# A change to a kernel

A Trainium2 kernel in Tile for eight cores. Each change is traced through the code before it is run; then its result is given, and at the end why.

## The inputs

From the reference program:

~~~python
kernel_name = 'mk_macaron_d1_jaxref_r8_a8f6b9'
_drawn_inputs = setup_float32
def setup_float32(seed: int=0):
    np.random.seed(seed)
    _w = jnp.asarray
    def _L0_attn_setup():
        import jax, jax.numpy as jnp
        import numpy as np
        B, L = (2, 512)
        D_MODEL, D_INNER, D_STATE, D_CONV, DT_RANK = (128, 256, 16, 4, 64)
        EPS = 1e-05
        key = jax.random.key(0)
        ks = jax.random.split(key, 8)
        s = lambda k, shape, scale=0.02: jax.random.normal(k, shape, jnp.float32) * scale
        A_init = jnp.tile(jnp.arange(1, D_STATE + 1, dtype=jnp.float32), (D_INNER, 1))
        return {'x': jax.random.normal(ks[0], (B, L, D_MODEL), jnp.float32), 'W_in': s(ks[1], (D_MODEL, 2 * D_INNER)), 'conv_w': s(ks[2], (D_INNER, D_CONV), 0.2), 'conv_b': jnp.zeros((D_INNER,), jnp.float32), 'W_x': s(ks[3], (D_INNER, DT_RANK + 2 * D_STATE)), 'W_dt': s(ks[4], (DT_RANK, D_INNER), 0.1), 'b_dt': jnp.full((D_INNER,), -4.6, jnp.float32), 'A_log': jnp.log(A_init), 'D_skip': jnp.ones((D_INNER,), jnp.float32), 'W_out': s(ks[5], (D_INNER, D_MODEL)), 'ln_g': jnp.ones((D_MODEL,), jnp.float32), 'ln_b': jnp.zeros((D_MODEL,), jnp.float32)}
    _L0_attn_in = _L0_attn_setup()
    def _L0_ffn_setup():
        import jax, jax.numpy as jnp
        import numpy as np
        B, S, DIM, FFN, E = (4, 256, 128, 512, 8)
        key = jax.random.key(0)
        k0, k1, k2, k3 = jax.random.split(key, 4)
        scale = 0.02
        return {'hidden_states': jax.random.normal(k0, (B, S, DIM), jnp.float32), 'router_w': jax.random.normal(k1, (DIM, E), jnp.float32) * scale, 'router_b': jnp.zeros((E,), jnp.float32), 'w1': jax.random.normal(k2, (E, DIM, 2 * FFN), jnp.float32) * scale, 'w2': jax.random.normal(k3, (E, FFN, DIM), jnp.float32) * scale}
    _L0_ffn_in = _L0_ffn_setup()
    _d = {'L0_attn_x': _L0_attn_in['x'], 'L0_attn_W_in': _L0_attn_in['W_in'], 'L0_attn_conv_w': _L0_attn_in['conv_w'], 'L0_attn_conv_b': _L0_attn_in['conv_b'], 'L0_attn_W_x': _L0_attn_in['W_x'], 'L0_attn_W_dt': _L0_attn_in['W_dt'], 'L0_attn_b_dt': _L0_attn_in['b_dt'], 'L0_attn_A_log': _L0_attn_in['A_log'], 'L0_attn_D_skip': _L0_attn_in['D_skip'], 'L0_attn_W_out': _L0_attn_in['W_out'], 'L0_attn_ln_g': _L0_attn_in['ln_g'], 'L0_attn_ln_b': _L0_attn_in['ln_b'], 'L0_ffn_router_w': _L0_ffn_in['router_w'], 'L0_ffn_router_b': _L0_ffn_in['router_b'], 'L0_ffn_w1': _L0_ffn_in['w1'], 'L0_ffn_w2': _L0_ffn_in['w2']}
    _x0 = _d['L0_attn_x']
    _d['L0_attn_x'] = jax.random.normal(jax.random.fold_in(jax.random.key(0), 1), (2, 1024, 128), dtype=_x0.dtype)
    del _x0
    return _d
def setup_float32(seed=0):
    import zlib
    import numpy as np
    out = dict(_drawn_inputs(seed))
    spreads = {'L0_attn_conv_b': (0.0, 0.1),
     'L0_attn_b_dt': (-4.599999904632568, 0.6),
     'L0_attn_D_skip': (1.0, 0.2),
     'L0_attn_ln_g': (1.0, 0.2),
     'L0_attn_ln_b': (0.0, 0.1),
     'L0_ffn_router_b': (0.0, 0.8)}
    factors = {'L0_attn_W_x': 8.0,
     'L0_attn_W_dt': 8.0,
     'L0_attn_A_log': 8.0,
     'L0_ffn_router_w': 8.0,
     'L0_ffn_w1': 8.0,
     'L0_ffn_w2': 8.0}
    for name, (base, spread) in spreads.items():
        noise = np.random.default_rng([zlib.crc32(name.encode()), seed]).standard_normal(out[name].shape)
        drawn = base * np.exp(spread * noise) if base else spread * noise
        out[name] = jnp.asarray(drawn.astype(out[name].dtype))
    for name, factor in factors.items():
        out[name] = (out[name] * factor).astype(out[name].dtype)
    return out
def setup_inputs():
    return {k: jnp.asarray(v).astype(jnp.bfloat16) for k, v in setup_float32(0).items()}
~~~

## The kernel

This version passes the check below.

~~~python
import concourse.bass as bass
from concourse import mybir
from concourse.libnrt import (
    PhysicalAddress,
    get_dma_mask_from_physical,
    logical_to_physical_core_id,
)
from concourse.kernels.custom_comms.operand import DstId, remote_transfer
F32 = mybir.dt.float32
F16 = mybir.dt.float16
BF = mybir.dt.bfloat16
U32 = mybir.dt.uint32
I32 = mybir.dt.int32
ACTF = mybir.ActivationFunctionType
ALU = mybir.AluOpType
POOL = mybir.EngineType.Pool
PEE = mybir.EngineType.PE
P = 128
T = 256
NE = 8
S = 16
SH = 8
BL = 64
NOV = 3
NB = NE + NOV
SLOTS = NB * BL
NG = NE // 2 + NOV
ENG = 16
RM = 12582912.0
ACTE = mybir.EngineType.Activation
DVEE = mybir.EngineType.DVE
def input_shard_spec():
    return {
        "L0_attn_x": ("core_a", ("core_b", "hbm"), None),
        "L0_attn_A_log": (("core_b", "hbm"), None),
    }
def phys_of(arm, rank):
    base = arm.logical - arm.logical % 8
    return logical_to_physical_core_id(base + rank, arm.node_id_4, trn_type="TRN2")
def engines(ps, pds, per):
    taken, out = 0, []
    for pd in pds:
        free = get_dma_mask_from_physical(ps, pd) & ~taken
        mine = [e for e in range(ENG) if free >> e & 1][:per]
        assert len(mine) == per
        m = sum(1 << e for e in mine)
        taken |= m
        out.append(m)
    return out
def send(tcc, arm, moves, sem, per):
    ps = arm.pa.phys
    pds = [phys_of(arm, r) for r, _, _ in moves]
    masks = engines(ps, pds, per)
    tr = []
    for (r, src, dst), pd, m in zip(moves, pds, masks):
        pa = PhysicalAddress.from_phys(pd)
        tr.append(
            remote_transfer(
                dst_ids=[DstId(rid=pa.rid, pnc=pa.pnc)],
                dma_engine_mask=m,
                remote_sem=sem.sem,
                src=src,
                dst=dst,
            )
        )
    tcc.remote_dma_fused(tr)
def kernel(tc, ins, outs):
    nc = tc.nc
    with (
        tc.tile_pool(name="sb", bufs=1) as sb,
        tc.tile_pool(name="rot", bufs=3) as rot,
        tc.tile_pool(name="dr", bufs=1, space=bass.MemoryType.DRAM) as dr,
        tc.manual_schedule(engines={ACTE, POOL, PEE, DVEE}),
    ):
        build(tc, nc, ins, outs, sb, rot, dr)
def build(tc, nc, ins, outs, sb, rot, dr):
    V, A, G, PE, SP = nc.vector, nc.scalar, nc.gpsimd, nc.tensor, nc.sync
    full = lambda t: t[tuple(slice(None) for _ in t.shape)]
    g = lambda k: full(ins["L0_attn_" + k])
    r = lambda k: full(ins["L0_ffn_" + k])
    out = full(outs[0])
    def st(name, shape, dt=F16):
        return sb.tile(shape, dt, name=name)
    def psum(name):
        return tc.tile_pool(name=name, bufs=1, space=bass.MemoryType.PSUM)
    def mm(o, l, x, a=True, z=True):
        PE.matmul(o, lhsT=l, rhs=x, start=a, stop=z)
    LNEXP = "natural_log_exp_and_others"
    x_sb = st("x_sb", [P, 2, P], BF)
    SP.dma_start(out=x_sb[:], in_=g("x")[0].rearrange("(p j) d -> p j d", j=2))
    rw = st("rw", [P, NE], BF)
    A.dma_start(out=rw[:], in_=r("router_w"))
    rb = st("rb", [P, NE], BF)
    A.dma_start(out=rb[:], in_=r("router_b").partition_broadcast(P))
    A.preload_act_table_set(LNEXP)
    w1 = st("w1", [P, NE, 1024], BF)
    w2 = st("w2", [P, NE, 4, P], BF)
    for e in range(0, NE, 2):
        SP.dma_start(out=w1[:, e:e + 2, :], in_=r("w1")[e:e + 2].rearrange("e p f -> p e f"))
    for e in range(0, NE, 2):
        SP.dma_start(out=w2[:, e:e + 2], in_=r("w2")[e:e + 2].rearrange("e (p k) d -> p e k d", k=4))
    w_in = st("w_in", [P, 512], BF)
    SP.dma_start(out=w_in[:], in_=g("W_in"))
    cw = st("cw", [P, 256, 4], BF)
    SP.dma_start(out=cw[:], in_=g("conv_w").partition_broadcast(P))
    w_x = st("w_x", [P, 2, 96], BF)
    SP.dma_start(out=w_x[:], in_=g("W_x").rearrange("(h p) c -> p h c", p=P))
    w_dt = st("w_dt", [64, 256], BF)
    SP.dma_start(out=w_dt[:], in_=g("W_dt"))
    a_log = st("a_log", [P, SH], BF)
    for hf in range(2):
        SP.dma_start(out=a_log[hf * 64:(hf + 1) * 64, :], in_=g("A_log")[:, hf * SH:(hf + 1) * SH])
    w_out = st("w_out", [P, 2, P], BF)
    SP.dma_start(out=w_out[:], in_=g("W_out").rearrange("(h p) c -> p h c", p=P))
    vecs = st("vecs", [2, 3, P], BF)
    for i, k in enumerate(("conv_b", "b_dt", "D_skip")):
        SP.dma_start(out=vecs[:, i, :], in_=g(k).rearrange("(h p) -> h p", p=P))
    ln_g = st("ln_g", [P, P], BF)
    SP.dma_start(out=ln_g[:], in_=g("ln_g").partition_broadcast(P))
    ln_b = st("ln_b", [P, P], BF)
    SP.dma_start(out=ln_b[:], in_=g("ln_b").partition_broadcast(P))
    imprecise = dict(allow_small_or_imprecise_dtypes=True)
    ones16 = st("ones16", [P, P])
    V.memset(ones16[:], 1.0)
    fill = st("fill", [P, 256])
    V.memset(fill[:], 0.0)
    eps = st("eps", [P, 1], F32)
    V.memset(eps[:], 1e-5)
    nrm8 = st("nrm8", [P, NE], F32)
    V.memset(nrm8[:], -RM)
    id16 = st("id16", [P, P])
    G.affine_select(out=id16[:], in_=ones16[:], pattern=[[-1, P]], compare_op=ALU.is_equal,
                    fill=0.0, base=0, channel_multiplier=1)
    dconst = st("dconst", [P, NE], F32)
    G.iota(dconst[:], pattern=[[-BL, NE]], base=NE * BL - BL, channel_multiplier=0, **imprecise)
    V.tensor_scalar(dconst[:], dconst[:], BL * RM, None, ALU.add)
    U16 = st("U16", [P, P])
    G.affine_select(out=U16[:], in_=ones16[:], pattern=[[1, P]], compare_op=ALU.is_gt,
                    fill=0.0, base=0, channel_multiplier=-1)
    iota8 = st("iota8", [P, NE], U32)
    G.iota(iota8[:], pattern=[[1, NE]], base=0, channel_multiplier=0)
    e64 = st("e64", [P, 2, NE])
    G.iota(e64[:, 0, :], pattern=[[BL, NE]], base=0, channel_multiplier=0, **imprecise)
    G.memset(e64[:, 1, :], -BL / 2)
    G.affine_select(out=e64[:], in_=e64[:], pattern=[[0, 2], [0, NE]], compare_op=ALU.is_equal,
                    fill=0.0, base=0, channel_multiplier=1)
    iotaS = st("iotaS", [P, SLOTS])
    G.iota(iotaS[:], pattern=[[1, SLOTS]], base=0, channel_multiplier=0, **imprecise)
    iota3 = st("iota3", [1, NOV], F32)
    G.iota(iota3[:], pattern=[[1, NOV]], base=0, channel_multiplier=0, **imprecise)
    slotp = st("slotp", [P, NG], F32)
    G.iota(slotp[:, 0:4], pattern=[[P, 4]], base=0, channel_multiplier=1, **imprecise)
    G.iota(slotp[:, 4:NG], pattern=[[BL, NOV]], base=NE * BL, channel_multiplier=1, **imprecise)
    ysb = st("ysb", [P, NG, P])
    V.memset(ysb[:, 4:NG, :], 0.0)
    rcs = st("rcs", [P, 1, NE], F32)
    halo = st("halo", [2, 2, 2, P])
    dtA = st("dtA", [P, 4, T], F32)
    UA = st("UA", [P, 4, 2, 64])
    BA = st("BA", [P, 4, 2, S])
    CA = dr.tile([S, 4, T], F16, name="CA")
    Y = st("Y", [P, 2, T])
    fin = st("fin", [P, 8, 2, P], BF)
    V.memset(halo[:], 0.0)
    V.memset(fin[:], 0.0)
    def warm(us, tile_):
        for _ in range(int(us * 3.5)):
            mm(tile_[:, 0:256], ones16[:], fill[:])
    def rstd(mv, tag, sd=False):
        rs = rot.tile([P, 2, 2], F32, name="rs" + tag)
        A.activation(rs[:, 0, :], mv[:, :, 1], ACTF.Ln, bias=eps[:])
        if sd:
            A.activation(rs[:, 1, :], rs[:, 0, :], ACTF.Exp, scale=0.5)
        A.activation(rs[:, 0, :], rs[:, 0, :], ACTF.Exp, scale=-0.5)
        return rs[:, 0, :], rs[:, 1, :]
    def stats(src, tag, mid=(None, None)):
        sb_ = rot.tile([P, 2, 6], F32, name="st" + tag)
        mv = rot.tile([P, 2, 2], F32, name="mv" + tag)
        for j in range(2):
            V.bn_stats(sb_[:, j, :], src(j))
            if mid[j]:
                mid[j]()
        for j in range(2):
            V.bn_aggr(mv[:, j, :], sb_[:, j, :])
        return mv
    def ffn(*args, **kw):
        with psum("psf") as ps:
            ffn_body(ps, *args, **kw)
    def ffn_body(ps, parts, src, res, dst, tag, xdt, mid=(None, None)):
        def bank():
            return ps.tile([P, 512], F32, name="q" + tag, bufs=6)
        def acc():
            return ps.tile([P, 512], F32, name="acc" + tag, bufs=2)
        first = tag == "1"
        np_ = len(parts)
        xT = rot.tile([P, np_, T], xdt, name="xT" + tag, bufs=1)
        pts = [bank() for _ in parts]
        warm(1.6 if first else 1.4, pts[0])
        if first:
            pr = acc()
            mm(pr[:, 0:NE], ones16[:], rw[:])
        mv = stats(src, "f", mid)
        for part, pt in zip(parts, pts):
            for j in range(2):
                mm(pt[:, j * P:(j + 1) * P], part[:, j, :], id16[:])
        for i in range(np_ - 1):
            A.copy(xT[:, i, :], pts[i][:, 0:T])
        rs, sd = rstd(mv, "f", True)
        if first:
            V.tensor_copy(rcs[:, 0, :], pr[:, 0:NE])
        kk = rot.tile([P, 2, NE], F32, name="kk")
        kb = rot.tile([P, 2, NE], F32, name="kb")
        V.tensor_tensor(out=kk[:], in0=rcs[:].to_broadcast([P, 2, NE]), in1=mv[:, :, 0:1].to_broadcast([P, 2, NE]), op=ALU.mult)
        V.tensor_copy(xT[:, np_ - 1, :], pts[-1][:, 0:T])
        V.tensor_tensor(out=kb[:], in0=rb[:].unsqueeze(1).to_broadcast([P, 2, NE]), in1=sd.unsqueeze(2).to_broadcast([P, 2, NE]), op=ALU.mult)
        V.tensor_tensor(out=kk[:], in0=kb[:], in1=kk[:], op=ALU.subtract)
        pl = acc()
        warm(0.3, pl)
        for j in range(2):
            for i in range(np_):
                mm(pl[:, j * NE:(j + 1) * NE], xT[:, i, j * P:(j + 1) * P], rw[:], i == 0, i == np_ - 1)
        lg = rot.tile([P, 2, NE], F32, name="lg")
        V.tensor_tensor(out=lg[:], in0=pl[:, 0:2 * NE].rearrange("p (j e) -> p j e", j=2), in1=kk[:], op=ALU.add)
        mx = rot.tile([P, 2, 8], F32, name="mx")
        mi = rot.tile([P, 2, 8], U32, name="mi")
        oh = rot.tile([P, 2, NE], F16, name="oh")
        for j in range(2):
            V.max(mx[:, j, :], lg[:, j, :])
        for j in range(2):
            V.max_index(mi[:, j, :], mx[:, j, :], lg[:, j, :])
        V.tensor_tensor(out=oh[:], in0=iota8[:].unsqueeze(1).to_broadcast([P, 2, NE]),
                        in1=mi[:, :, 0:1].to_broadcast([P, 2, NE]), op=ALU.is_equal)
        pk = acc()
        cs = pk[:, 0:2 * NE].rearrange("p (j e) -> p j e", j=2)
        cq = pk[:, 2 * NE:4 * NE].rearrange("p (j e) -> p j e", j=2)
        cnt = pk[:, 4 * NE:5 * NE]
        warm(0.8, pk)
        mm(cnt, ones16[:], e64[:, 1, :], True, False)
        mm(cnt, ones16[:], oh[:, 0, :], False, False)
        mm(cnt, ones16[:], oh[:, 1, :], False, True)
        for tgt, base in ((cs, False), (cq, True)):
            for j in range(2):
                if base:
                    mm(tgt[:, j, :], ones16[:], e64[:, 0, :], True, False)
                if j:
                    mm(tgt[:, j, :], ones16[:], oh[:, 0, :], not base, False)
                mm(tgt[:, j, :], U16[:], oh[:, j, :], not base and not j, True)
        nmr = rot.tile([P, 2], F32, name="nmr")
        nmx = rot.tile([P, 2], F32, name="nmx")
        V.scalar_tensor_tensor(out=nmr[:], in0=mv[:, :, 0], scalar=-1.0, in1=rs, op0=ALU.mult, op1=ALU.mult)
        V.scalar_tensor_tensor(out=nmx[:], in0=mx[:, :, 0], scalar=-1.0, in1=rs, op0=ALU.mult, op1=ALU.mult)
        xn = rot.tile([P, 2, P], F16, name="xn")
        for j in range(2):
            A.activation(xn[:, j, :], src(j), ACTF.Identity, bias=nmr[:, j:j + 1], scale=rs[:, j:j + 1])
        ex = rot.tile([P, 2, NE], F32, name="ex")
        sm = rot.tile([P, 2], F32, name="sm")
        mp = rot.tile([P, 2], F32, name="mp")
        for j in range(2):
            A.activation(ex[:, j, :], lg[:, j, :], ACTF.Exp, bias=nmx[:, j:j + 1], scale=rs[:, j:j + 1], accum_out=sm[:, j:j + 1])
        A.preload_act_table_set("silu_and_others")
        ov = rot.tile([P, NE], F32, name="ov")
        inc = rot.tile([P, NE], F32, name="inc")
        dd = rot.tile([P, NE], F32, name="dd")
        V.tensor_scalar(ov[:], cnt, (1.0 - 1e-3) / BL, RM, ALU.mult, ALU.add)
        V.tensor_tensor_scan(out=inc[:], data0=nrm8[:], data1=ov[:], initial=0.0, op0=ALU.add, op1=ALU.add)
        V.scalar_tensor_tensor(out=dd[:], in0=ov[:], scalar=float(-BL), in1=dconst[:], op0=ALU.mult, op1=ALU.add)
        V.scalar_tensor_tensor(out=dd[:], in0=inc[:], scalar=float(BL), in1=dd[:], op0=ALU.mult, op1=ALU.add)
        gq = rot.tile([P, 2, NE], F32, name="gq")
        V.scalar_tensor_tensor(out=gq[:], in0=cs, scalar=float(BL), in1=dd[:].unsqueeze(1).to_broadcast([P, 2, NE]),
                               op0=ALU.is_ge, op1=ALU.mult)
        V.tensor_tensor(out=gq[:], in0=cq, in1=gq[:], op=ALU.add)
        V.tensor_tensor(out=gq[:], in0=gq[:], in1=oh[:], op=ALU.mult)
        pos = rot.tile([P, 2], F32, name="pos")
        V.reduce_sum(pos[:], gq[:], axis=mybir.AxisListType.X)
        OH = rot.tile([P, 2, SLOTS], F16, name="OH", bufs=1)
        cuts = ((0, 256), (256, SLOTS))
        for lo, hi in cuts:
            for j in range(2):
                V.tensor_scalar(OH[:, j, lo:hi], iotaS[:, lo:hi], pos[:, j:j + 1], None, ALU.is_equal)
        p16 = rot.tile([P, 2], F16, name="p16")
        A.copy(p16[:], pos[:])
        xs = rot.tile([P, SLOTS], F16, name="xs", bufs=1)
        ga, gb = bank(), bank()
        warm(1.3, ga)
        for gx, (lo, hi) in zip((ga, gb), cuts):
            for j in range(2):
                mm(gx[:, 0:hi - lo], xn[:, j, :], OH[:, j, lo:hi], j == 0, j == 1)
        V.tensor_copy(xs[:, 0:256], ga[:, 0:256])
        A.copy(xs[:, 256:], gb[:, 0:SLOTS - 256])
        eq = rot.tile([1, NOV, NE], F32, name="eq")
        V.tensor_tensor(out=eq[:], in0=inc[0:1, :].unsqueeze(1).to_broadcast([1, NOV, NE]),
                        in1=iota3[:].unsqueeze(2).to_broadcast([1, NOV, NE]), op=ALU.is_le)
        ef = rot.tile([1, NOV], F32, name="ef")
        V.reduce_sum(ef[:], eq[:], axis=mybir.AxisListType.X)
        ei = rot.tile([1, NOV], I32, name="ei")
        V.tensor_scalar(ei[:], ef[:], float(NE - 1), None, ALU.min)
        V.reciprocal(mp[:], sm[:])
        V.tensor_scalar(mp[:], mp[:], 0.5, None, ALU.mult)
        ppb = acc()
        for j in range(2):
            mm(ppb[:, j * P:(j + 1) * P], p16[:, j:j + 1].to_broadcast([P, P]), id16[:])
        posb = rot.tile([P, T], F16, name="posb")
        A.copy(posb[:], ppb[:, 0:T])
        OT = rot.tile([P, NG, T], F16, name="OT", bufs=1)
        for q in range(4):
            G.tensor_scalar(OT[:, q, :], posb[:], slotp[:, q:q + 1], None, ALU.is_equal)
        ot_left = [4, 5, 6]
        ev = []
        def w1_of(b, half, k):
            if b < NE:
                w = w1[:, b, half * 512:(half + 1) * 512]
            else:
                w = w1[:, bass.ds(ev[b - NE], 1), half * 512:(half + 1) * 512].rearrange("p a f -> p (a f)")
            return w.rearrange("p (m k) -> p k m", k=4)[:, k, :]
        def w2_of(b, k):
            if b < NE:
                return w2[:, b, k, :]
            return w2[:, bass.ds(ev[b - NE], 1), k, :].rearrange("p a d -> p (a d)")
        hh = rot.tile([P, NB, 4, BL], F16, name="hh", bufs=1)
        def up(step):
            qs = [bank(), bank()]
            n = len(step) * 256
            for half in range(2):
                for i, b in enumerate(step):
                    for k in range(4):
                        c = (4 * i + k) * BL
                        yield lambda c=c, b=b, half=half, k=k: mm(
                            qs[half][:, c:c + BL], w1_of(b, half, k), xs[:, b * BL:(b + 1) * BL])
            def evac():
                sa = rot.tile([P, 512], F16, name="sa")
                A.activation(sa[:, 0:n], qs[0][:, 0:n], ACTF.Silu)
                b0 = step[0]
                V.tensor_tensor(out=hh[:, b0:b0 + len(step)].rearrange("p b k t -> p (b k t)"), in0=qs[1][:, 0:n],
                                in1=sa[:, 0:n], op=ALU.mult)
                if ot_left:
                    q = ot_left.pop(0)
                    V.tensor_scalar(OT[:, q, :], posb[:], slotp[:, q:q + 1], None, ALU.is_equal)
            yield evac
        def run(gen):
            for f in gen:
                f()
        def mix(main, side, every):
            n = 0
            for f in main:
                f()
                n += 1
                if n % every == 0:
                    f2 = next(side, None)
                    if f2 is not None:
                        f2()
        def chain(*steps):
            for s_ in steps:
                yield from up(s_)
        side = chain((8, 9), (10,))
        run(up((0, 1)))
        _, vals = nc.values_load_multi_w_load_instructions(
            ei[:], engines=[PEE], min_val=0, max_val=NE - 1,
            skip_runtime_bounds_check_because="clamped to 0..7 above")
        ev.extend(vals)
        for s_ in ((2, 3), (4, 5), (6, 7)):
            mix(up(s_), side, 2)
        run(side)
        A.preload_act_table_set(LNEXP)
        ya, yd_, yc = acc(), acc(), bank()
        def down(blocks):
            for b in blocks:
                if b < 6:
                    o = ya[BL * (b % 2):BL * (b % 2) + BL, b // 2 * P:b // 2 * P + P]
                elif b < NE:
                    o = yc[BL * (b % 2):BL * (b % 2) + BL, 0:P]
                else:
                    o = yd_[0:BL, (b - NE) * P:(b - NE + 1) * P]
                for k in range(4):
                    yield lambda b=b, k=k, o=o: mm(o, hh[:, b, k, :], w2_of(b, k), k == 0, k == 3)
        side = down((8, 9, 10))
        run(down((0, 1, 2, 3)))
        mix(down((4, 5)), side, 2)
        mix(down((6, 7)), side, 2)
        run(side)
        V.tensor_copy(ysb[:, 0:3, :].rearrange("p a b -> p (a b)"), ya[:, 0:384])
        V.tensor_copy(ysb[:, 3, :], yc[:, 0:P])
        A.copy(ysb[0:BL, 4:NG, :].rearrange("p a b -> p (a b)"), yd_[0:BL, 0:NOV * P])
        py = [bank(), bank()]
        for j in range(2):
            for q in range(NG):
                mm(py[j][:, 0:P], OT[:, q, j * P:(j + 1) * P], ysb[:, q, :], q == 0, q == NG - 1)
            V.scalar_tensor_tensor(out=dst(j), in0=py[j][:, 0:P], scalar=mp[:, j:j + 1], in1=res(j),
                                   op0=ALU.mult, op1=ALU.add)
    def mixer(ps):
        def bb():
            return ps.tile([P, 1024], F32, name="bb", bufs=3)
        def acc():
            return ps.tile([P, 512], F32, name="acc", bufs=2)
        pv = acc()
        for i in range(3):
            mm(pv[:, 2 * i:2 * i + 2], vecs[:, i, :], id16[0:2, 0:2])
        cols = st("cols", [P, 3, 2], F32)
        Wk = st("Wk", [P, 4, 256])
        for k in (3, 2, 1, 0):
            G.tensor_tensor(out=Wk[:, k, :], in0=w_in[:, 0:256], in1=cw[:, :, k], op=ALU.mult)
        I2 = st("I2", [P, 64])
        G.tensor_tensor(out=I2[:], in0=id16[:, 0:64], in1=id16[:, 64:128], op=ALU.add)
        Aneg = st("Aneg", [P, SH], F32)
        xn2 = st("xn2", [P, 2, P])
        mvb = stats(lambda j: x1[:, j, :], "b")
        V.tensor_copy(cols[:].rearrange("p a b -> p (a b)"), pv[:, 0:6])
        rsb, _ = rstd(mvb, "b")
        A.activation(Aneg[:], a_log[:], ACTF.Exp)
        A.preload_act_table_set("silu_and_others")
        for j in (1, 0):
            V.tensor_scalar(xn2[:, j, :], x1[:, j, :], mvb[:, j, 0:1], rsb[:, j:j + 1], ALU.subtract, ALU.mult)
        for arm in tc.SwitchCoreId([POOL], n=256):
            rank = arm.logical % 8
            slot = 0 if (rank % 4) != 3 else 1
            send(tcc, arm, [((rank & 4) + ((rank + 1) & 3), xn2[P - 2:P, :, :], halo[:, slot, :, :])], s_halo, 8)
        G.tensor_scalar(Aneg[:], Aneg[:], -1.0, None, ALU.mult)
        tcc.wait_inc(s_halo, 8, acquire=[halo[:]])
        x1b = st("x1b", [P, 2, P], F32)
        for j in range(2):
            G.tensor_tensor(out=x1b[:, j, :], in0=x1[:, j, :], in1=ln_b[:], op=ALU.add)
        pt = bb()
        warm(1.8, pt)
        for j in (1, 0):
            mm(pt[:, j:T:2], xn2[:, j, :], id16[:])
        xT = st("xT", [P, T])
        V.tensor_copy(xT[:], pt[:, 0:T])
        pc = bb()
        warm(0.4, pc)
        for h in range(2):
            for k in (3, 2, 1, 0):
                sft = 3 - k
                mm(pc[:, h * 512 + sft:h * 512 + T], Wk[:, k, h * P:(h + 1) * P], xT[:, 0:T - sft], k == 3, False)
        hT = st("hT", [P, 4])
        ph = acc()
        for j in range(2):
            mm(ph[:, j:4:2], halo[:, 0, j, :], id16[0:2, 0:2])
        V.tensor_copy(hT[:], ph[:, 0:4])
        pz = bb()
        for h in range(2):
            mm(pz[:, h * T:(h + 1) * T], w_in[:, 256 + h * P:256 + (h + 1) * P], xT[:])
        for h in range(2):
            for k in range(3):
                mm(pc[:, h * 512:h * 512 + 3 - k], Wk[:, k, h * P:(h + 1) * P], hT[:, k + 1:4], False, k == 2)
        xc = st("xc", [P, 2, T])
        sz = st("sz", [P, 2, T])
        for h in range(2):
            A.activation(xc[:, h, :], pc[:, h * 512:h * 512 + T], ACTF.Silu, bias=cols[:, 0, h:h + 1])
        A.activation(sz[:].rearrange("p a b -> p (a b)"), pz[:, 0:512], ACTF.Silu)
        A.preload_act_table_set(LNEXP)
        pd = acc()
        for h in range(2):
            mm(pd[0:96, 0:T], w_x[:, h, :], xc[:, h, :], h == 0, h == 1)
        dbl = st("dbl", [96, T])
        V.tensor_copy(dbl[:], pd[0:96, 0:T])
        pB = acc()
        for j in range(2):
            for h in range(2):
                mm(pB[:, j * S:(j + 1) * S], xc[:, h, j * P:(j + 1) * P], w_x[:, h, 64:80], h == 0, h == 1)
        BT = st("BT", [P, 2, S])
        V.tensor_copy(BT[:].rearrange("p a b -> p (a b)"), pB[:, 0:2 * S])
        for arm in tc.SwitchCoreId([POOL], n=256):
            rank = arm.logical % 8
            q, die = rank % 4, rank & 4
            send(tcc, arm, [(die + p, BT[:].rearrange("p j c -> p (j c)"), BA[:, q].rearrange("p j c -> p (j c)"))
                            for p in range(4)], s_b, 4)
            send(tcc, arm, [(die + p, dbl[80:96, :], CA[:, q, :]) for p in range(4)], s_c, 4)
        tcc.wait_inc(s_b, 16, acquire=[BA[:]])
        pdt = bb()
        warm(0.2, pdt)
        for h in range(2):
            mm(pdt[:, h * 512:h * 512 + T], w_dt[:, h * P:(h + 1) * P], dbl[0:64, :])
        xm = st("xm", [P, 2, T], F32)
        lx = st("lx", [P, 2, T], F32)
        dt = st("dt", [P, 2, T], F32)
        u = st("u", [P, 2, T])
        UT = st("UT", [P, 4, 2, 64])
        pu = [acc(), acc()]
        warm(1.5, pu[0])
        for h in range(2):
            V.tensor_scalar(xm[:, h, :], pdt[:, h * 512:h * 512 + T], cols[:, 1, h:h + 1], 30.0, ALU.add, ALU.min)
        for h in range(2):
            A.activation(lx[:, h, :], xm[:, h, :], ACTF.Exp)
            A.activation(lx[:, h, :], lx[:, h, :], ACTF.Ln, bias=1.0)
        yd = st("yd", [P, 2, T])
        def skip(h):
            V.scalar_tensor_tensor(out=yd[:, h, :], in0=xc[:, h, :], scalar=cols[:, 2, h:h + 1], in1=sz[:, h, :],
                                   op0=ALU.mult, op1=ALU.mult)
        skip(0)
        for h in range(2):
            V.scalar_tensor_tensor(out=dt[:, h, :], in0=pdt[:, h * 512:h * 512 + T], scalar=cols[:, 1, h:h + 1],
                                   in1=lx[:, h, :], op0=ALU.add, op1=ALU.max)
            V.tensor_tensor(out=u[:, h, :], in0=dt[:, h, :], in1=xc[:, h, :], op=ALU.mult)
        for h in range(2):
            puv = pu[h][:, 0:256].rearrange("p (q j c) -> p q j c", q=2, j=2)
            for j in range(2):
                mm(puv[:, :, j, :], u[:, h, j * P:(j + 1) * P], id16[:])
            (V.tensor_copy if h else A.copy)(UT[:, 2 * h:2 * h + 2], puv)
        skip(1)
        B8 = BA[:].rearrange("p q j c -> p (q j) c")
        U8 = UA[:].rearrange("p q j c -> p (q j) c")
        Bds = [st(f"Bd{sl}", [P, 8, 2, P]) for sl in range(SH)]
        def make_bd(sl, c):
            G.affine_select(out=Bds[sl][:, 4 * c:4 * c + 4],
                            in_=B8[:, 4 * c:4 * c + 4, sl:sl + SH + 1:SH].unsqueeze(3).to_broadcast([P, 4, 2, P]),
                            pattern=[[0, 4], [0, 2], [-1, P]], compare_op=ALU.is_equal, fill=0.0, base=0,
                            channel_multiplier=1)
        make_bd(0, 0)
        make_bd(0, 1)
        for arm in tc.SwitchCoreId([POOL], n=256):
            rank = arm.logical % 8
            q, die = rank % 4, rank & 4
            for hf in range(2):
                send(tcc, arm, [(die + p, dt[(p % 2) * 64:(p % 2) * 64 + 64, p // 2, :],
                                 dtA[hf * 64:hf * 64 + 64, q, :]) for p in range(4)], s_dt, 4)
        make_bd(1, 0)
        for arm in tc.SwitchCoreId([POOL], n=256):
            rank = arm.logical % 8
            q, die = rank % 4, rank & 4
            send(tcc, arm, [(die + p, UT[:, p].rearrange("p j c -> p (j c)"), UA[:, q].rearrange("p j c -> p (j c)"))
                            for p in range(4)], s_u, 4)
        tcc.wait_inc(s_dt, 32, acquire=[dtA[:]])
        tcc.wait_inc(s_u, 16, acquire=[UA[:]])
        tcc.wait_inc(s_c, 16, acquire=[CA[:]])
        make_bd(1, 1)
        for sl in range(2, SH):
            make_bd(sl, 0)
            make_bd(sl, 1)
        Cb = st("Cb", [P, SH, 4 * T])
        for sl in range(SH):
            for hf in range(2):
                SP.dma_start(out=Cb[hf * 64:(hf + 1) * 64, sl, :],
                             in_=CA[sl + SH * hf, :, :].rearrange("q t -> (q t)").partition_broadcast(64))
        dtf = dtA[:].rearrange("p q t -> p (q t)")
        ys = st("ys", [64, 4, T])
        pbs, dAs, hss, hCs = {}, {}, {}, {}
        on_pool = (2, 3, 4)
        LAST = SH - 1
        def feed(sl):
            pbs[sl] = bb()
            if sl == 0:
                warm(1.0, pbs[0])
            for i in range(8):
                for hf in range(2):
                    mm(pbs[sl][hf * 64:(hf + 1) * 64, i * P:(i + 1) * P], U8[:, i, :], Bds[sl][:, i, hf, :])
        def decay(sl):
            dAs[sl] = rot.tile([P, 4 * T], F16, name="dA")
            A.activation(dAs[sl][:], dtf, ACTF.Exp, scale=Aneg[:, sl:sl + 1])
        def scan(sl, a, z):
            if a == 0:
                hss[sl] = rot.tile([P, 4 * T], F16, name="hs", bufs=7)
                hCs[sl] = rot.tile([P, 4 * T], F16, name="hC", bufs=7)
            V.tensor_tensor_scan(out=hss[sl][:, a:z], data0=dAs[sl][:, a:z], data1=pbs[sl][:, a:z],
                                 initial=0.0 if a == 0 else hss[sl][:, a - 1:a], op0=ALU.mult, op1=ALU.add)
        def times_c(sl, a, z):
            (G if sl in on_pool else V).tensor_tensor(out=hCs[sl][:, a:z], in0=hss[sl][:, a:z], in1=Cb[:, sl, a:z], op=ALU.mult)
        def ysum(sl):
            cuts = [(0, 512), (512, 1024)] if sl < LAST else [(0, 512), (512, 768), (768, 1024)]
            for a, z in cuts:
                c = a // 512
                mm(yacc[c][0:64, a - 512 * c:z - 512 * c], I2[:], hCs[sl][:, a:z], sl == 0, sl == LAST and z % 512 == 0)
        for sl in range(3):
            feed(sl)
            decay(sl)
        yacc = [acc(), acc()]
        scan(0, 0, 1024)
        feed(3)
        decay(3)
        scan(1, 0, 1024)
        feed(4)
        decay(4)
        times_c(0, 0, 1024)
        ysum(0)
        scan(2, 0, 1024)
        feed(5)
        decay(5)
        times_c(1, 0, 1024)
        ysum(1)
        times_c(2, 0, 1024)
        scan(3, 0, 1024)
        feed(6)
        decay(6)
        times_c(3, 0, 1024)
        scan(4, 0, 1024)
        feed(7)
        decay(7)
        times_c(4, 0, 1024)
        ysum(2)
        scan(5, 0, 1024)
        scan(6, 0, 1024)
        times_c(5, 0, 1024)
        ysum(3)
        ysum(5)
        scan(7, 0, 768)
        times_c(6, 0, 1024)
        ysum(4)
        ysum(6)
        times_c(7, 0, 768)
        scan(7, 768, 1024)
        times_c(7, 768, 1024)
        ysum(7)
        A.copy(ys[:, 0:2, :].rearrange("p a b -> p (a b)"), yacc[0][0:64, :])
        V.tensor_copy(ys[:, 2:4, :].rearrange("p a b -> p (a b)"), yacc[1][0:64, :])
        for arm in tc.SwitchCoreId([POOL], n=256):
            rank = arm.logical % 8
            q, die = rank % 4, rank & 4
            send(tcc, arm, [(die + p, ys[:, p, :], Y[(q % 2) * 64:(q % 2) * 64 + 64, q // 2, :]) for p in range(4)], s_y, 4)
        tcc.wait_inc(s_y, 16, acquire=[Y[:]])
        yg = st("yg", [P, 2, T])
        po = bb()
        warm(1.6, po)
        for j in range(2):
            for h in range(2):
                mm(po[:, j * 512:j * 512 + P], yd[:, h, j:T:2], w_out[:, h, :], h == 0, False)
        for h in range(2):
            V.tensor_tensor(out=yg[:, h, :], in0=Y[:, h, :], in1=sz[:, h, :], op=ALU.mult)
        for h in range(2):
            for j in range(2):
                mm(po[:, j * 512:j * 512 + P], yg[:, h, j:T:2], w_out[:, h, :], False, h == 1)
        mvc = stats(lambda j: po[:, j * 512:j * 512 + P], "c")
        rsc, _ = rstd(mvc, "c")
        an = st("an", [P, 2, P], F32)
        for j in range(2):
            V.scalar_tensor_tensor(out=an[:, j, :], in0=po[:, j * 512:j * 512 + P], scalar=mvc[:, j, 0:1], in1=ln_g[:],
                                   op0=ALU.subtract, op1=ALU.mult)
        for j in range(2):
            V.scalar_tensor_tensor(out=x2[:, j, :], in0=an[:, j, :], scalar=rsc[:, j:j + 1], in1=x1b[:, j, :],
                                   op0=ALU.mult, op1=ALU.add)
            A.copy(xhi[:, j, :], x2[:, j, :])
    def split(j):
        V.tensor_tensor(out=xlo[:, j, :], in0=x2[:, j, :], in1=xhi[:, j, :], op=ALU.subtract)
    x1 = st("x1", [P, 2, P], F32)
    x2 = st("x2", [P, 2, P], F32)
    xhi = st("xhi", [P, 2, P], BF)
    xlo = st("xlo", [P, 2, P])
    with tc.collective(replica_groups=[list(range(8))], sems=7,
                       shared_outs=[halo[:], dtA[:], UA[:], BA[:], CA[:], Y[:], fin[:]]) as tcc:
        s_halo, s_dt, s_u, s_b, s_c, s_y, s_fin = tcc.sems
        ffn([x_sb], lambda j: x_sb[:, j, :], lambda j: x_sb[:, j, :], lambda j: x1[:, j, :], "1", BF)
        with psum("psm") as ps:
            mixer(ps)
        x3 = st("x3", [P, 2, P], BF)
        ffn([xhi, xlo], lambda j: x2[:, j, :], lambda j: x2[:, j, :], lambda j: x3[:, j, :], "2", F16,
            mid=(lambda: split(0), lambda: split(1)))
        for arm in tc.SwitchCoreId([POOL], n=256):
            rank = arm.logical % 8
            if rank:
                send(tcc, arm, [(0, x3[:].rearrange("p a b -> p (a b)"), fin[:, rank].rearrange("p a b -> p (a b)"))], s_fin, 8)
            else:
                tcc.wait_inc(s_fin, 7 * 8, acquire=[fin[:]])
        of = out.rearrange("b (c p j) d -> p (b c) (j d)", c=4, p=P)
        SP.dma_start(out=of[:, 0], in_=x3[:].rearrange("p j d -> p (j d)"))
        SP.dma_start(out=of[:, 1:4], in_=fin[:, 1:4].rearrange("p q j d -> p q (j d)"))
        A.dma_start(out=of[:, 4:8], in_=fin[:, 4:8].rearrange("p q j d -> p q (j d)"))
~~~

## The check

Each version is built for the chip and then run in the instruction-level simulator with its race detector on. The run must end, and the outputs must be finite and agree with the reference within bounds. A version can fail by a data race, a semaphore race, a deadlock, NaN or inf, wrong values, a read of memory that it has not written, or a refusal by the build. The simulator fills memory that was never written with NaN and refuses most reads of bytes that still belong to an earlier tile. Tile gives a tile its slot at its first write; tiles of one tag take their slots in the order in which the code first writes them, while other ready work may be reordered; a deadlock over slots is found when the kernel is built.

## Change 1, to the kernel above

~~~diff
--- before.py
+++ after.py
@@ -26,6 +26,7 @@
 SLOTS = NB * BL
 NG = NE // 2 + NOV
 ENG = 16
+MINE = 1024
 RM = 12582912.0
 ACTE = mybir.EngineType.Activation
 DVEE = mybir.EngineType.DVE
@@ -137,15 +138,19 @@
     U16 = st("U16", [P, P])
     G.affine_select(out=U16[:], in_=ones16[:], pattern=[[1, P]], compare_op=ALU.is_gt,
                     fill=0.0, base=0, channel_multiplier=-1)
+    G.affine_select(out=U16[:], in_=U16[:], pattern=[[1, P]], compare_op=ALU.not_equal,
+                    fill=float(-MINE), base=0, channel_multiplier=-1)
     iota8 = st("iota8", [P, NE], U32)
     G.iota(iota8[:], pattern=[[1, NE]], base=0, channel_multiplier=0)
     e64 = st("e64", [P, 2, NE])
-    G.iota(e64[:, 0, :], pattern=[[BL, NE]], base=0, channel_multiplier=0, **imprecise)
+    G.iota(e64[:, 0, :], pattern=[[BL, NE]], base=MINE, channel_multiplier=0, **imprecise)
     G.memset(e64[:, 1, :], -BL / 2)
     G.affine_select(out=e64[:], in_=e64[:], pattern=[[0, 2], [0, NE]], compare_op=ALU.is_equal,
                     fill=0.0, base=0, channel_multiplier=1)
-    iotaS = st("iotaS", [P, SLOTS])
-    G.iota(iotaS[:], pattern=[[1, SLOTS]], base=0, channel_multiplier=0, **imprecise)
+    iotaB = st("iotaB", [P, BL])
+    G.iota(iotaB[:], pattern=[[1, BL]], base=-MINE, channel_multiplier=0, **imprecise)
+    iotaO = st("iotaO", [P, NOV * BL])
+    G.iota(iotaO[:], pattern=[[1, NOV * BL]], base=NE * BL, channel_multiplier=0, **imprecise)
     iota3 = st("iota3", [1, NOV], F32)
     G.iota(iota3[:], pattern=[[1, NOV]], base=0, channel_multiplier=0, **imprecise)
     slotp = st("slotp", [P, NG], F32)
@@ -164,7 +169,7 @@
     V.memset(halo[:], 0.0)
     V.memset(fin[:], 0.0)
     def warm(us, tile_):
-        for _ in range(int(us * 3.5)):
+        for _ in range(int(us * 4.4)):
             mm(tile_[:, 0:256], ones16[:], fill[:])
     def rstd(mv, tag, sd=False):
         rs = rot.tile([P, 2, 2], F32, name="rs" + tag)
@@ -214,8 +219,14 @@
         V.tensor_copy(xT[:, np_ - 1, :], pts[-1][:, 0:T])
         V.tensor_tensor(out=kb[:], in0=rb[:].unsqueeze(1).to_broadcast([P, 2, NE]), in1=sd.unsqueeze(2).to_broadcast([P, 2, NE]), op=ALU.mult)
         V.tensor_tensor(out=kk[:], in0=kb[:], in1=kk[:], op=ALU.subtract)
+        nmr = rot.tile([P, 2], F32, name="nmr")
+        V.scalar_tensor_tensor(out=nmr[:], in0=mv[:, :, 0], scalar=-1.0, in1=rs, op0=ALU.mult, op1=ALU.mult)
+        xn = rot.tile([P, 2, P], F16, name="xn")
+        for j in range(2):
+            A.activation(xn[:, j, :], src(j), ACTF.Identity, bias=nmr[:, j:j + 1], scale=rs[:, j:j + 1])
+        A.preload_act_table_set("silu_and_others")
         pl = acc()
-        warm(0.3, pl)
+        warm(0.8 if first else 0.3, pl)
         for j in range(2):
             for i in range(np_):
                 mm(pl[:, j * NE:(j + 1) * NE], xT[:, i, j * P:(j + 1) * P], rw[:], i == 0, i == np_ - 1)
@@ -230,81 +241,80 @@
             V.max_index(mi[:, j, :], mx[:, j, :], lg[:, j, :])
         V.tensor_tensor(out=oh[:], in0=iota8[:].unsqueeze(1).to_broadcast([P, 2, NE]),
                         in1=mi[:, :, 0:1].to_broadcast([P, 2, NE]), op=ALU.is_equal)
+        pr_ = bank()
         pk = acc()
-        cs = pk[:, 0:2 * NE].rearrange("p (j e) -> p j e", j=2)
+        cs = pr_[:, 0:2 * NE].rearrange("p (j e) -> p j e", j=2)
         cq = pk[:, 2 * NE:4 * NE].rearrange("p (j e) -> p j e", j=2)
         cnt = pk[:, 4 * NE:5 * NE]
-        warm(0.8, pk)
+        warm(0.7, pk)
+        mm(cs[:, 0, :], U16[:], oh[:, 0, :])
+        mm(cs[:, 1, :], ones16[:], oh[:, 0, :], True, False)
+        mm(cs[:, 1, :], U16[:], oh[:, 1, :], False, True)
         mm(cnt, ones16[:], e64[:, 1, :], True, False)
         mm(cnt, ones16[:], oh[:, 0, :], False, False)
         mm(cnt, ones16[:], oh[:, 1, :], False, True)
-        for tgt, base in ((cs, False), (cq, True)):
+        for j in range(2):
+            mm(cq[:, j, :], ones16[:], e64[:, 0, :], True, False)
+            if j:
+                mm(cq[:, j, :], ones16[:], oh[:, 0, :], False, False)
+            mm(cq[:, j, :], U16[:], oh[:, j, :], False, True)
+        nmx = rot.tile([P, 2], F32, name="nmx")
+        V.scalar_tensor_tensor(out=nmx[:], in0=mx[:, :, 0], scalar=-1.0, in1=rs, op0=ALU.mult, op1=ALU.mult)
+        OH = rot.tile([P, 2, SLOTS], F16, name="OH", bufs=1)
+        def pick(e0, j):
+            V.tensor_tensor(out=OH[:, j, e0 * BL:(e0 + 4) * BL].rearrange("p (e r) -> p e r", r=BL),
+                            in0=cs[:, j, e0:e0 + 4].unsqueeze(2).to_broadcast([P, 4, BL]),
+                            in1=iotaB[:].unsqueeze(1).to_broadcast([P, 4, BL]), op=ALU.is_equal)
+        def gather(t, lo, hi):
             for j in range(2):
-                if base:
-                    mm(tgt[:, j, :], ones16[:], e64[:, 0, :], True, False)
-                if j:
-                    mm(tgt[:, j, :], ones16[:], oh[:, 0, :], not base, False)
-                mm(tgt[:, j, :], U16[:], oh[:, j, :], not base and not j, True)
-        nmr = rot.tile([P, 2], F32, name="nmr")
-        nmx = rot.tile([P, 2], F32, name="nmx")
-        V.scalar_tensor_tensor(out=nmr[:], in0=mv[:, :, 0], scalar=-1.0, in1=rs, op0=ALU.mult, op1=ALU.mult)
-        V.scalar_tensor_tensor(out=nmx[:], in0=mx[:, :, 0], scalar=-1.0, in1=rs, op0=ALU.mult, op1=ALU.mult)
-        xn = rot.tile([P, 2, P], F16, name="xn")
-        for j in range(2):
-            A.activation(xn[:, j, :], src(j), ACTF.Identity, bias=nmr[:, j:j + 1], scale=rs[:, j:j + 1])
-        ex = rot.tile([P, 2, NE], F32, name="ex")
-        sm = rot.tile([P, 2], F32, name="sm")
-        mp = rot.tile([P, 2], F32, name="mp")
-        for j in range(2):
-            A.activation(ex[:, j, :], lg[:, j, :], ACTF.Exp, bias=nmx[:, j:j + 1], scale=rs[:, j:j + 1], accum_out=sm[:, j:j + 1])
-        A.preload_act_table_set("silu_and_others")
+                mm(t[:, 0:hi - lo], xn[:, j, :], OH[:, j, lo:hi], j == 0, j == 1)
         ov = rot.tile([P, NE], F32, name="ov")
         inc = rot.tile([P, NE], F32, name="inc")
         dd = rot.tile([P, NE], F32, name="dd")
+        gq = rot.tile([P, 2, NE], F32, name="gq")
+        pos = rot.tile([P, 2], F32, name="pos")
+        p16 = rot.tile([P, 2], F16, name="p16")
+        eq = rot.tile([1, NOV, NE], F32, name="eq")
+        ef = rot.tile([1, NOV], F32, name="ef")
+        ei = rot.tile([1, NOV], I32, name="ei")
+        xs = rot.tile([P, SLOTS], F16, name="xs", bufs=1)
+        ga, gb, go = bank(), bank(), bank()
+        warm(0.7, ga)
+        pick(0, 0)
+        pick(0, 1)
+        gather(ga, 0, 256)
+        A.copy(xs[:, 0:256], ga[:, 0:256])
         V.tensor_scalar(ov[:], cnt, (1.0 - 1e-3) / BL, RM, ALU.mult, ALU.add)
+        pick(4, 0)
         V.tensor_tensor_scan(out=inc[:], data0=nrm8[:], data1=ov[:], initial=0.0, op0=ALU.add, op1=ALU.add)
+        pick(4, 1)
+        gather(gb, 256, 512)
+        A.copy(xs[:, 256:512], gb[:, 0:256])
         V.scalar_tensor_tensor(out=dd[:], in0=ov[:], scalar=float(-BL), in1=dconst[:], op0=ALU.mult, op1=ALU.add)
+        V.tensor_tensor(out=eq[:], in0=inc[0:1, :].unsqueeze(1).to_broadcast([1, NOV, NE]),
+                        in1=iota3[:].unsqueeze(2).to_broadcast([1, NOV, NE]), op=ALU.is_le)
         V.scalar_tensor_tensor(out=dd[:], in0=inc[:], scalar=float(BL), in1=dd[:], op0=ALU.mult, op1=ALU.add)
-        gq = rot.tile([P, 2, NE], F32, name="gq")
-        V.scalar_tensor_tensor(out=gq[:], in0=cs, scalar=float(BL), in1=dd[:].unsqueeze(1).to_broadcast([P, 2, NE]),
+        V.reduce_sum(ef[:], eq[:], axis=mybir.AxisListType.X)
+        V.scalar_tensor_tensor(out=gq[:], in0=cs, scalar=float(BL - MINE), in1=dd[:].unsqueeze(1).to_broadcast([P, 2, NE]),
                                op0=ALU.is_ge, op1=ALU.mult)
+        V.tensor_scalar(ei[:], ef[:], float(NE - 1), None, ALU.min)
         V.tensor_tensor(out=gq[:], in0=cq, in1=gq[:], op=ALU.add)
         V.tensor_tensor(out=gq[:], in0=gq[:], in1=oh[:], op=ALU.mult)
-        pos = rot.tile([P, 2], F32, name="pos")
         V.reduce_sum(pos[:], gq[:], axis=mybir.AxisListType.X)
-        OH = rot.tile([P, 2, SLOTS], F16, name="OH", bufs=1)
-        cuts = ((0, 256), (256, SLOTS))
-        for lo, hi in cuts:
+        G.tensor_copy(p16[:], pos[:])
+        for j in range(2):
+            V.tensor_scalar(OH[:, j, 512:], iotaO[:], pos[:, j:j + 1], None, ALU.is_equal)
+        OT = rot.tile([P, NG, T], F16, name="OT", bufs=1)
+        posb = rot.tile([P, T], F16, name="posb")
+        ot_left = []
+        def back():
+            ppb = acc()
             for j in range(2):
-                V.tensor_scalar(OH[:, j, lo:hi], iotaS[:, lo:hi], pos[:, j:j + 1], None, ALU.is_equal)
-        p16 = rot.tile([P, 2], F16, name="p16")
-        A.copy(p16[:], pos[:])
-        xs = rot.tile([P, SLOTS], F16, name="xs", bufs=1)
-        ga, gb = bank(), bank()
-        warm(1.3, ga)
-        for gx, (lo, hi) in zip((ga, gb), cuts):
-            for j in range(2):
-                mm(gx[:, 0:hi - lo], xn[:, j, :], OH[:, j, lo:hi], j == 0, j == 1)
-        V.tensor_copy(xs[:, 0:256], ga[:, 0:256])
-        A.copy(xs[:, 256:], gb[:, 0:SLOTS - 256])
-        eq = rot.tile([1, NOV, NE], F32, name="eq")
-        V.tensor_tensor(out=eq[:], in0=inc[0:1, :].unsqueeze(1).to_broadcast([1, NOV, NE]),
-                        in1=iota3[:].unsqueeze(2).to_broadcast([1, NOV, NE]), op=ALU.is_le)
-        ef = rot.tile([1, NOV], F32, name="ef")
-        V.reduce_sum(ef[:], eq[:], axis=mybir.AxisListType.X)
-        ei = rot.tile([1, NOV], I32, name="ei")
-        V.tensor_scalar(ei[:], ef[:], float(NE - 1), None, ALU.min)
-        V.reciprocal(mp[:], sm[:])
-        V.tensor_scalar(mp[:], mp[:], 0.5, None, ALU.mult)
-        ppb = acc()
-        for j in range(2):
-            mm(ppb[:, j * P:(j + 1) * P], p16[:, j:j + 1].to_broadcast([P, P]), id16[:])
-        posb = rot.tile([P, T], F16, name="posb")
-        A.copy(posb[:], ppb[:, 0:T])
-        OT = rot.tile([P, NG, T], F16, name="OT", bufs=1)
-        for q in range(4):
-            G.tensor_scalar(OT[:, q, :], posb[:], slotp[:, q:q + 1], None, ALU.is_equal)
-        ot_left = [4, 5, 6]
+                mm(ppb[:, j * P:(j + 1) * P], p16[:, j:j + 1].to_broadcast([P, P]), id16[:])
+            A.copy(posb[:], ppb[:, 0:T])
+            ot_left.extend((4, 5, 6, 3))
+            for q in range(3):
+                G.tensor_scalar(OT[:, q, :], posb[:], slotp[:, q:q + 1], None, ALU.is_equal)
         ev = []
         def w1_of(b, half, k):
             if b < NE:
@@ -353,37 +363,50 @@
                 yield from up(s_)
         side = chain((8, 9), (10,))
         run(up((0, 1)))
+        run(up((2, 3)))
+        gather(go, 512, SLOTS)
+        V.tensor_copy(xs[:, 512:], go[:, 0:NOV * BL])
+        back()
         _, vals = nc.values_load_multi_w_load_instructions(
             ei[:], engines=[PEE], min_val=0, max_val=NE - 1,
             skip_runtime_bounds_check_because="clamped to 0..7 above")
         ev.extend(vals)
-        for s_ in ((2, 3), (4, 5), (6, 7)):
+        for s_ in ((4, 5), (6, 7)):
             mix(up(s_), side, 2)
         run(side)
-        A.preload_act_table_set(LNEXP)
-        ya, yd_, yc = acc(), acc(), bank()
+        ya, yd_, yb, yc = acc(), acc(), bank(), bank()
         def down(blocks):
             for b in blocks:
-                if b < 6:
+                if b < 4:
                     o = ya[BL * (b % 2):BL * (b % 2) + BL, b // 2 * P:b // 2 * P + P]
                 elif b < NE:
-                    o = yc[BL * (b % 2):BL * (b % 2) + BL, 0:P]
+                    o = (yb if b < 6 else yc)[BL * (b % 2):BL * (b % 2) + BL, 0:P]
                 else:
                     o = yd_[0:BL, (b - NE) * P:(b - NE + 1) * P]
                 for k in range(4):
                     yield lambda b=b, k=k, o=o: mm(o, hh[:, b, k, :], w2_of(b, k), k == 0, k == 3)
         side = down((8, 9, 10))
         run(down((0, 1, 2, 3)))
+        A.copy(ysb[:, 0:2, :].rearrange("p a b -> p (a b)"), ya[:, 0:256])
+        A.preload_act_table_set(LNEXP)
+        ex = rot.tile([P, 2, NE], F32, name="ex")
+        sm = rot.tile([P, 2], F32, name="sm")
+        mp = rot.tile([P, 2], F32, name="mp")
+        for j in range(2):
+            A.activation(ex[:, j, :], lg[:, j, :], ACTF.Exp, bias=nmx[:, j:j + 1], scale=rs[:, j:j + 1], accum_out=sm[:, j:j + 1])
         mix(down((4, 5)), side, 2)
-        mix(down((6, 7)), side, 2)
+        mix(down((6, 7)), side, 1)
         run(side)
-        V.tensor_copy(ysb[:, 0:3, :].rearrange("p a b -> p (a b)"), ya[:, 0:384])
+        V.tensor_copy(ysb[:, 2, :], yb[:, 0:P])
+        V.tensor_copy(ysb[0:BL, 4:NG, :].rearrange("p a b -> p (a b)"), yd_[0:BL, 0:NOV * P])
         V.tensor_copy(ysb[:, 3, :], yc[:, 0:P])
-        A.copy(ysb[0:BL, 4:NG, :].rearrange("p a b -> p (a b)"), yd_[0:BL, 0:NOV * P])
+        V.reciprocal(mp[:], sm[:])
+        V.tensor_scalar(mp[:], mp[:], 0.5, None, ALU.mult)
         py = [bank(), bank()]
-        for j in range(2):
-            for q in range(NG):
-                mm(py[j][:, 0:P], OT[:, q, j * P:(j + 1) * P], ysb[:, q, :], q == 0, q == NG - 1)
+        order = (0, 1, 2, 4, 5, 6, 3)
+        for j in range(2):
+            for q in order:
+                mm(py[j][:, 0:P], OT[:, q, j * P:(j + 1) * P], ysb[:, q, :], q == order[0], q == order[-1])
             V.scalar_tensor_tensor(out=dst(j), in0=py[j][:, 0:P], scalar=mp[:, j:j + 1], in1=res(j),
                                    op0=ALU.mult, op1=ALU.add)
     def mixer(ps):
~~~

### Trace

1. The hunks in order.
   - A constant `MINE = 1024` is added.
   - `U16` gets a second Pool `affine_select` in place.
   - `e64[:, 0, :]` gets `base=MINE`. `iotaS` is replaced by `iotaB` [P, 64] and `iotaO` [P, 192].
   - `warm` uses factor 4.4.
   - `nmr`, `xn` and the silu table preload move ahead of `pl`.
   - `cs` moves to its own q-tag bank `pr_`; `cq` and `cnt` stay in `pk`.
   - `OH` columns 0:512 come from `pick`, and columns 512:704 from `iotaO`. The gather is split over `ga`, `gb`, `go`.
   - `p16` is copied on Pool. `ppb`, `posb` and part of `OT` move into `back()`.
   - The up steps are reordered, and the LNEXP preload and `ex` move into the down phase.
   - `yb` is new, and the `ysb` evacuation and the q order of `py` change.

2. What does `U16` hold now? The first select keeps 1 where f − p > 0. The second keeps its input where f − p is not 0 and fills −1024 on the diagonal. With `U16` as lhsT, output row m is the sum over p of U16[p, m]·oh[p, e]: the count of earlier tokens of e, minus 1024 if m itself chose e. All values are exact in fp16 and in the fp32 accumulation. The in-place select has each lane read and rewrite its own partition, so no other Pool core's bytes are involved.

3. Does `pick` give the old one-hot? For j=0, a token with rank 5 in expert 2 has cs = −1019. `iotaB` runs −1024..−961, so r=5 matches, column 2·64+5 = 133. For other experts cs ≥ 0 and nothing matches. Rank 63 gives −961, the last match; rank 64 gives −960, no match, which is overflow. The largest rank, 255, gives −769. For j=1, the `ones16` product with `oh[:, 0, :]` adds the first half's count. `pick(0, j)` fills 0:256 and `pick(4, j)` 256:512, so all 512 columns are written.

4. Does `pos` keep its value? `e64[0, 0, e]` is 64e+1024, at most 1472 and a multiple of 64, exact in fp16. The chosen expert has cq = 64e+1024+rank−1024 = 64e+rank. The threshold `float(BL - MINE)` is −960, true exactly for rank ≥ 64 at the chosen expert. At other experts cs ≥ 0 also passes and cq carries 1024, but `in1=oh[:], op=ALU.mult` zeroes them before `reduce_sum`. Overflow columns test 512..703 against `iotaO`, exact in fp16. The old values stand.

5. Are the accumulation flags sound in the two banks? `cs[:, 0]` is one start-and-stop matmul; `cs[:, 1]` then starts, clearing bits of a bank whose first group is finished. In `pk`, `cnt` ends before `cq[:, 0]` starts, and that ends before `cq[:, 1]` starts. The Trainium skill's PSUM page says a first matmul clears the bits of the whole bank in its quadrants and no data, so a closed group survives.

6. Operand legality. `pick` takes `in0` from PSUM and `in1` from SBUF, one PSUM tensor only, with shapes [P,4,64] throughout. `gq` likewise has at most one PSUM input in each instruction. `G.tensor_copy(p16[:], pos[:])` and the Pool `OT` ops use SBUF only. `go`, `yd_`, `yb`, `yc` are read by Vector. Values to 704 fit fp16. `iotaB` has a negative base into fp16, and −1024 is representable.

7. Can the q tag (6 slots) deadlock? For FFN 1 the first writes are pts0, `pr_`, `ga`, `gb`, then qs pair (0,1): six. Pair (2,3) needs releases: pts0 is freed by the xT copy, `ga` by `A.copy`, `pr_` by `gq`. On Vector, `gq` sits before the evacuation of (0,1) and needs only `cs`, `dd`. For FFN 2 there are two pts banks, so qs1 of (0,1) takes one of those, already read. `go` is first written after pair (2,3). Its data needs the `OH[:, j, 512:]` writes, which precede those evacuations on Vector. No cycle.

8. Later q tiles. In `mix(up((4, 5)), side, 2)` the 17 main steps yield 8 side steps, half 0 of (8,9). In (6,7) another 8 finish its matmuls. Live at once are at most pair (4,5), the side pair and pair (6,7), six, and in the code (4,5) is evacuated before (6,7) begins. `run(side)` then evacuates (8,9) and does 8 matmuls plus an evacuation for (10). `yb`, `yc` and `py` follow finished pairs.

9. The acc tag (2 slots): pr, `pl`, `pk`, `ppb`, `ya`, `yd_`. `ppb` follows the `lg` read of `pl`; `ya` follows the `ov` and `gq` reads of `pk`; `yd_` follows `A.copy(posb...)`. Each release is by an op earlier than the need on its engine.

10. Is every `OT` plane written? Pool writes 0, 1, 2. `ot_left` is empty at the evacuations of (0,1) and (2,3), then holds 4,5,6,3. Evacuations of (4,5), (6,7), (8,9), (10) pop exactly four, so all seven are written before `py`. The list is tested when `evac` runs, after `back()`.

11. `xs` and registers. Blocks 0..3 read 0:256, blocks 4..7 read 256:512, blocks 8..10 read 512:704. Each is copied before its step in the code. `ev` is filled before the lazy side steps call `w1_of`.

12. Down phase. `ya` takes b=0..3 into columns 0:256 over both partition halves, matching `ysb[:, 0:2, :]`. `yb` holds 4,5 and `yc` 6,7. `yd_` gets 12 side matmuls: 4 in the first mix and 8 in the second at every 1. Main and side groups lie in different banks. `order` starts at 0 and ends at 3, each plane once, flags on the first and last.

13. Activation tables. `xn` is Identity, after the Ln and Exp of `rstd`. Could an Exp run under silu? The only later Exp, `ex`, follows `preload_act_table_set(LNEXP)`, and all Silu steps end before the down phase. Copy and identity are in every set, by the Trainium skill's ScalarE page. `mp` is computed after `sm` and before `dst`.

14. Leftovers. `iotaS` and the outer `cuts` have no remaining reader; `ysum` has its own `cuts`. `warm` counts change, for example 1.6 gives 7 and 0.2 still gives 0, all writing zeros that later starts overwrite or that nothing reads. SBUF shrinks by the index tables.

15. Weighing. No fault is found. The riskiest new access is `pick` reading `cs` against `iotaB`; it closes on the −1024 diagonal and on `base=-MINE`, with `oh` masking the rest of `gq`. The remaining doubt is a builder rule on the broadcast operands or the negative iota base. A pass is forecast.

Verdict before the run: it passes the check (chance of passing: 86 in 100).

### Result

The version passed the check.

## Why change 1 passed

A near version read memory that it had not written, or went out of bounds:

~~~text
concourse.bass_interp.WorkerFailure: Worker process crashed during simulation: 1 (exit code 1), 2 (exit code 1), 3 (exit code 1), 4 (exit code 1), 5 (exit code 1), 6 (exit code 1), 7 (exit code 1), 8 (exit code 1)
Worker 1 raised RuntimeError: Attempt to read data for sbuf tensor posb_309 (id: 70) accessed memory that's uninitialized
(The other workers' errors are in this exception's `raised`, and on stderr.)
~~~

From that version to this one:

~~~diff
--- before.py
+++ after.py
@@ -307,5 +307,5 @@
         OT = rot.tile([P, NG, T], F16, name="OT", bufs=1)
         posb = rot.tile([P, T], F16, name="posb")
-        ot_left = [4, 5, 6, 3]
+        ot_left = []
         def back():
             ppb = acc()
@@ -313,4 +313,5 @@
                 mm(ppb[:, j * P:(j + 1) * P], p16[:, j:j + 1].to_broadcast([P, P]), id16[:])
             A.copy(posb[:], ppb[:, 0:T])
+            ot_left.extend((4, 5, 6, 3))
             for q in range(3):
                 G.tensor_scalar(OT[:, q, :], posb[:], slotp[:, q:q + 1], None, ALU.is_equal)
~~~

The place that could most easily have broken is the moment at which `evac` begins to use `posb`. Each `evac` tests `if ot_left:` when it is executed, and a popped entry issues a Vector `tensor_scalar` that reads `posb[:]`. The change runs `run(up((0, 1)))` and `run(up((2, 3)))` before `back()`, and `back()` holds `A.copy(posb[:], ppb[:, 0:T])`, the first write of `posb`.

This version starts with `ot_left = []` and calls `ot_left.extend((4, 5, 6, 3))` only after that copy. The first two evacuations therefore touch no `posb`. The remaining four, for (4,5), (6,7), (8,9) and (10), pop four entries, and Pool writes planes 0 to 2, so all seven planes exist before `py`.

The near version filled the list at once. Its evacuations of (0,1) and (2,3) would read `posb` ahead of its writer in program order, so no dependency could hold them. The message names that tile: `sbuf tensor posb_309` "uninitialized". The rule comes from the check and that message: a read must follow the write in the traced code. In the kernel before the change, `A.copy(posb[:], ppb[:, 0:T])` stood ahead of every `up` step, so a list filled from the start was safe there.

On a chip. No chip run of this version is shown, and a pass in the simulator leaves that open.

The trace in hindsight. Step 10 decided it: "`ot_left` is empty at the evacuations of (0,1) and (2,3)" and "The list is tested when `evac` runs, after `back()`" give the exact order that the near version lacks, though step 15 ranked `pick` as the riskiest access.

Step 8 is right in "In `mix(up((4, 5)), side, 2)` the 17 main steps yield 8 side steps, half 0 of (8,9)". A two-block step yields 2·2·4 = 16 matmuls and one evacuation, 17, so 8 side steps is right, and half 0 of (8,9) is 8 matmuls: the numbers stand on recount. 

The pass settles step 15's doubt about the broadcast operands and the negative iota base for build and simulator.

To carry over. When a change moves a tile's first write later, into a helper, find every deferred reader fed by a Python list or closure, and check that the list is still empty at each evacuation executed before that helper.
